# A change to a kernel

A Trainium2 kernel in Tile. Each change is traced through the code before it is run; then its result is given, and at the end why.

## The inputs

From the reference program:

~~~python
kernel_name = 'mk_adaln_ffn_d4_seqx_r4_0d8495'
~~~

The reference program's inputs, by name, type and shape:

~~~text
x: float32 [2, 1024, 256]
cond_1024: float32 [2, 256]
mask_SxS_bk0: bool [1024, 1024]
L0_cond_weight: float32 [256, 256]
L0_ffn_gate_w: float32 [256, 32]
L0_ffn_shared_gate_w: float32 [256, 512]
L0_ffn_shared_up_w: float32 [256, 512]
L0_ffn_shared_down_w: float32 [512, 256]
L0_ffn_routed_gate_w: float32 [32, 256, 512]
L0_ffn_routed_up_w: float32 [32, 256, 512]
L0_ffn_routed_down_w: float32 [32, 512, 256]
L1_cond_Wq: float32 [256, 256]
L1_cond_Wk: float32 [256, 256]
L1_cond_Wv: float32 [256, 256]
L1_cond_Wt: float32 [256, 256]
L1_cond_Wo: float32 [256, 256]
L1_ffn_sim_matrix: float32 [256, 16]
L1_ffn_gates: float32 [16]
L1_ffn_q_proj: float32 [16, 256, 128]
L1_ffn_k_proj: float32 [16, 256, 128]
L1_ffn_v_proj: float32 [16, 256, 128]
L1_ffn_o_proj: float32 [16, 128, 256]
L2_cond_W_router: float32 [8, 512]
L2_cond_router_bias: float32 [8]
L2_cond_s_w1: float32 [2, 512, 256]
L2_cond_s_w3: float32 [2, 512, 256]
L2_cond_s_w2: float32 [2, 256, 512]
L2_cond_r_w1: float32 [8, 256, 256]
L2_cond_r_w2: float32 [8, 256, 256]
L2_ffn_gate_W: float32 [8, 256]
L2_ffn_w1_e: float32 [8, 256, 1024]
L2_ffn_w3_e: float32 [8, 256, 1024]
L2_ffn_w2_e: float32 [8, 1024, 256]
L2_ffn_w1_s: float32 [8, 256, 128]
L2_ffn_w3_s: float32 [8, 256, 128]
L2_ffn_w2_s: float32 [8, 128, 256]
L3_cond_router_W: float32 [512, 8]
L3_cond_router_bias: float32 [8]
L3_cond_w1: float32 [256, 512]
L3_cond_w3: float32 [256, 512]
L3_cond_w2: float32 [512, 256]
L3_cond_W1e: float32 [8, 256, 256]
L3_cond_W2e: float32 [8, 256, 256]
L3_ffn_Wg: float32 [256, 16]
L3_ffn_W1: float32 [16, 256, 512]
L3_ffn_b1: float32 [16, 512]
L3_ffn_W2: float32 [16, 512, 256]
L3_ffn_b2: float32 [16, 256]
~~~

## The kernel

This version passes the check below. Parts that the changes do not touch are left out, as marked.

~~~python
from contextlib import ExitStack
from itertools import chain
import concourse.bass as bass
import concourse.tile as tile
from concourse import mybir
from concourse._compat import with_exitstack
from concourse.masks import make_identity
F32 = mybir.dt.float32
I32 = mybir.dt.int32
U32 = mybir.dt.uint32
U8 = mybir.dt.uint8
BF16 = mybir.dt.bfloat16
AF = mybir.ActivationFunctionType
ALU = mybir.AluOpType
AX = mybir.AxisListType
PSUM = bass.MemoryType.PSUM
DRAM = bass.MemoryType.DRAM
P = 128
D = 256
DR = D + 2
S = 1024
N = 2048
NT = N // P
# ... lines 24 to 29 stand in the diff
class Ctx:
    pass
class Ring:
    def __init__(self, t, n):
        self.t, self.n, self.i, self.held = t, n, 0, set()
    def take(self, m=1, hold=None):
        while self.i + m > self.n or self.held & set(range(self.i, self.i + m)):
            self.i = self.i + 1 if self.i + m < self.n else 0
        i, self.i = self.i, self.i + m
        if hold is not None:
            self.held |= set(range(i, i + m))
            hold += range(i, i + m)
        return self.t[:, i * 1024:(i + m) * 1024]
# ... lines 43 to 45 left out
class Sets:
    def __init__(self, t):
        self.t, self.c = t, {}
    def tile(self, shape, dtype, name, tag):
        i = self.c.get(tag, 0)
        self.c[tag] = i + 1
        j = 2 * ("ew1", "ew3", "ew2").index(tag) + i % 2
        ap = self.t[:, j * 2048:(j + 1) * 2048]
        if dtype != F32:
            ap = ap.bitcast(dtype)
        if len(shape) == 3:
            ap = ap.rearrange("p (a b) -> p a b", b=shape[2])
        return ap
# ... lines 59 to 65 stand in the diff
    make_identity(nc, k.ident)
    k.ones = cp.tile([P, P], F32, name="ones")
    nc.vector.memset(k.ones, 1.0)
    k.before = cp.tile([P, P], F32, name="before")
    nc.gpsimd.affine_select(out=k.before, in_=k.ones, compare_op=ALU.is_ge, fill=0.0,
                            base=-1, pattern=[[1, P]], channel_multiplier=-1)
# ... lines 72 to 76 left out
    nc.gpsimd.affine_select(out=k.hm, in_=k.ones[:, 0:8], compare_op=ALU.is_ge, fill=0.0,
                            base=0, pattern=[[-16, 8]], channel_multiplier=1)
    nc.gpsimd.affine_select(out=k.hm, in_=k.hm, compare_op=ALU.is_ge, fill=0.0,
                            base=15, pattern=[[16, 8]], channel_multiplier=-1)
    ii = k.zero.bitcast(I32)[:, 0:CAP]
    nc.gpsimd.iota(ii, pattern=[[1, CAP]], base=0, channel_multiplier=0)
    k.iota = cp.tile([P, CAP], F32, name="iota")
# ... lines 84 to 87 left out
    nc.gpsimd.iota(it, pattern=[[P, NT]], base=0, channel_multiplier=1)
    k.tok = cp.tile([P, NT], F32, name="tok")
# ... lines 90 to 108 left out
def _consts1(k, cp):
# ... lines 110 to 112 left out
    nc.gpsimd.affine_select(out=k.sel, in_=k.sel, compare_op=ALU.is_equal, fill=0.0,
                            base=0, pattern=[[-1, 16], [0, P]], channel_multiplier=1)
# ... lines 115 to 131 left out
    ixf = pool.tile([P, NT, 8], F32, name=name + "_ixf", tag="ixf")
# ... lines 133 to 138 left out
def _one_hot(k, pool, ixf, n, E, name, tag=None):
    oh = pool.tile([P, NT, E], F32, name=name, tag=tag or name)
# ... lines 141 to 150 left out
def _route(k, pool, psum, M, cum, E, T, nslots, nsets, name):
# ... lines 152 to 159 left out
    cs = pool.tile([P, E], F32, name=name + "_cs", tag="r_cs")
# ... lines 161 to 168 left out
    end = pool.tile([P, E], F32, name=name + "_end", tag="r_end")
    nc.vector.tensor_tensor_scan(end, k.ones[:, 0:E], nt, 0.0, ALU.mult, ALU.add)
    base = pool.tile([P, E], F32, name=name + "_base", tag="r_base")
    nc.vector.tensor_sub(base, end, nt)
    nc.vector.tensor_scalar_mul(base, base, float(T))
    pos = pool.tile([P, NT, E], F32, name=name + "_pos", tag="r_pos")
# ... lines 175 to 178 left out
    of = pool.tile([P, nslots], F32, name=name + "_of", tag="r_of")
# ... lines 180 to 187 left out
    eid = pool.tile([1, nslots], I32, name=name + "_eid", tag="r_eid")
    nc.vector.tensor_copy(eid, ef)
    used = pool.tile([1, 1], I32, name=name + "_used", tag="r_used")
    nc.vector.tensor_copy(used, end[0:1, E - 1:E])
    return pos, eid, of, used
def _rows_of(k, pool, oh, pos, E, name, tag=None):
    nc = k.nc
    t = pool.tile([P, NT, E], F32, name=name + "_w", tag="rt")
    nc.vector.tensor_mul(t, oh, pos)
    f = pool.tile([P, NT], F32, name=name + "_f", tag="r_f")
    nc.vector.tensor_reduce(f, t, AX.X, ALU.add)
# ... lines 199 to 204 stand in the diff
                                                              mybir.DependencyReason.DATA))
class Rows:
    def __init__(self, k, ap, zero):
        self.k, self.ap, self.n = k, ap, 0
        self.old, self.new, self.read = [], [], [i.ins.name for i in zero]
    def begin(self):
        self.n += 1
        self.old, self.new, self.read = self.read, [], []
    def scatter(self, rows, idx, ref=None, **end):
        k = self.k
        i = k.nc.gpsimd.indirect_dma_start(out=self.ap, out_offset=bass.IndirectOffsetOnAxis(ap=idx, axis=0),
                                           in_=rows, in_offset=None, **end)
        group = "%s%d" % (self.ap.tensor.name, self.n)
        k.tc.declare_no_dep(i.ins, group=group, reason="rows of their own")
# ... lines 219 to 223 left out
    def paced(self, rows, idxs):
        todo = [(rows[:, t, :], idx[:, t:t + 1]) for t in range(NT) for idx in idxs]
        return [lambda ref=None, a=a: self.scatter(*a, ref) for a in todo]
    def load(self, dst, src):
        i = self.k.nc.sync.dma_start(dst, src)
        _after(self.k, i, self.new)
        self.read.append(i.ins.name)
        return i
class Lead:
    def __init__(self, k, routing, at, per):
        self.k, self.at, self.per = k, at, per
        self.n, self.sends, self.made, self.late = 0, [], None, max(at)
        self.parts = routing(self)
        while 0 in self.at:
            self.part()
    def part(self):
        self.at = self.at[1:]
        next(self.parts, None)
# ... lines 242 to 247 stand in the diff
                    self.sends.pop(0)()
        elif self.n > self.late:
            for _ in range(min(self.per, len(self.sends))):
                self.sends.pop(0)(mul)
    def finish(self):
        while self.sends:
# ... lines 254 to 261 stand in the diff
    return k.nc.sync.dma_start(dst.rearrange("(p r) d -> p r d", p=P).rearrange("p (m r) d -> p m (r d)", r=n),
                               _bc(src.rearrange("p r d -> p (r d)"), 1, [P, m, n * d]))
def _token_major(k, psum, src, t, ref=None):
    ps = psum.tile([P, 2, P], F32, name="ps_tm", tag="t", bufs=2)
    for c in range(2):
        i = k.nc.tensor.transpose(ps[:, c, :], src[:, c, t * P:(t + 1) * P], k.ident)
        if ref is not None:
            _behind(k, i, ref)
    return ps.rearrange("p c d -> p (c d)")
def _channel_major(k, psum, rows, ref=None, made=None):
    ps = psum.tile([P, 2, P], F32, name="ps_cm", tag="t", bufs=2)
# ... lines 273 to 282 left out
        ps = psum.tile([E, 4, P], F32, name="ps_gt", tag="t", bufs=2)
# ... lines 284 to 287 left out
    ps = psum.tile([P, TB], F32, name="ps_sp", tag="sp", bufs=2)
    k.nc.tensor.matmul(ps, k.sel[0:E, e, :], GT[0:E, tb * TB:(tb + 1) * TB], start=True, stop=True)
    return ps
def _layer0(k):
    nc, A, XT, HT, Xt, Ht = k.nc, k.A, k.XT, k.HT, k.Xt, k.Ht
    E, F, T, NOV = 32, 512, P, 21
    C = 96
    NS = E * C // T
# ... lines 296 to 302 left out
    def weights(src):
        ws = [k.ring.take().rearrange("p (c f) -> p c f", f=f) for f in (F, F, D)]
        for w, n in zip(ws, ("L0_r1", "L0_r3", "L0_r2")):
            sent.append(nc.sync.dma_start(w, A[n][src].rearrange("o (c p) f -> p (o c) f", p=P)))
        return ws
    units = [k.R[:, i * 1024:(i + 1) * 1024] for i in (*range(5, 20), 0, 1)] + \
        [XT[:, c, h * 1024:(h + 1) * 1024] for c in range(2) for h in range(2)] + [HT[:, c, 0:1024] for c in range(2)]
    ws = [[None] * 3 for _ in range(E)]
    kinds = [("L0_r1", F), ("L0_r3", F), ("L0_r2", D)]
    todo = [(e, j) for e in range(E) for j in range(3)]
    def ahead(free, ref=None):
# ... lines 314 to 321 left out
        rp = ctx.enter_context(tc_pool(k, "l0r", 1))
        pool = ctx.enter_context(tc_pool(k, "l0p", 2))
        psum = ctx.enter_context(tc_pool(k, "l0ps", 4, PSUM))
        warm = psum.tile([P, 4, P], F32, name="warm0", tag="mm")
        for _ in range(4):
# ... lines 327 to 334 left out
        hold = []
# ... lines 336 to 367 left out
        def stream(t, mm=None):
# ... lines 369 to 396 left out
        got = []
        shared(0, lead)
        rows, eid, nov, end = got
# ... lines 400 to 402 left out
        slots = Slots(k, pool, psum, ref=sent[-1])
# ... lines 404 to 432 left out
    k.ring.i = 7
# ... lines 434 to 445 left out
        k.ring.held = set(held)
        slots = Slots(k, pool, psum)
# ... lines 448 to 459 left out
        k.ring.i, k.ring.held = free[0], set(free[1])
    def rest(clear=False):
# ... lines 462 to 505 left out
    oh = _one_hot(k, pool, ixf, 0, E, name + "_oh", "s_oh")
# ... lines 507 to 518 left out
    w = pool.tile([P, NT, E], F32, name=name + "_w", tag="rt")
# ... lines 520 to 522 left out
    cs = pool.tile([P, E], F32, name=name + "_cs", tag="s_cs")
# ... lines 524 to 530 left out
    end = pool.tile([P, E], F32, name=name + "_end", tag="s_end")
    nc.vector.tensor_tensor_scan(end, k.ones[:, 0:E], nt, 0.0, ALU.mult, ALU.add)
    base = pool.tile([P, E], F32, name=name + "_base", tag="s_base")
# ... lines 534 to 547 left out
    rows = keep.tile([P, NT], U32, name=name + "_rows", tag="s_rows")
# ... lines 549 to 589 left out
    nc, A = k.nc, k.A
# ... lines 591 to 599 left out
        mm = pool.tile([P, S], U8, name="l1_mm", bufs=2)
# ... lines 601 to 610 left out
    nc.tensor.matmul(pd, k.ones, d1, start=True, stop=True)
# ... lines 612 to 654 left out
        E = 16
# ... lines 656 to 696 left out
    nc, (_, row) = k.nc, _layer1_sums(k)
# ... lines 698 to 702 left out
    nc, XT, Xt = k.nc, k.XT, k.Xt
    E, w = 16, k.w1
# ... lines 705 to 710 left out
        last = i
# ... lines 712 to 714 left out
        for _ in range(n):
# ... lines 716 to 748 left out
            ps = psum.tile([P, TB], F32, name=name, tag="mm")
# ... lines 750 to 862 left out
        hi = _inv_sqrt(nc, pool, hn, [P, 2], "s_hi")
# ... lines 864 to 868 left out
        ixf = pool.tile([P, 2, 8], F32, name="s_ixf")
# ... lines 870 to 938 left out
        col, rows = _layer1_sums(k)
# ... lines 940 to 942 left out
        W1, W3, _ = k.l2
# ... lines 944 to 971 left out
    nc, A, XT, HT = k.nc, k.A, k.XT, k.HT
# ... lines 973 to 1099 left out
    nc, A, XT, HT = k.nc, k.A, k.XT, k.HT
    E = 16
# ... lines 1102 to 1231 left out
def _logits(k, psum, pool, src, w, E, name, dst, func=None, bias=None):
    nc = k.nc
    ps = psum.tile([P, TB], F32, name="ps_lt", tag="mm")
# ... lines 1235 to 1243 left out
        nc.scalar.activation(lt, ps, func, bias=bias)
# ... lines 1245 to 1248 left out
def _behind(k, inst, ref):
    k.tc.add_manual_dep(inst.ins, ref.ins.name,
                        mybir.DependencyInfo(mybir.DependencyClass.NoSync,
                                             mybir.DependencyReason.SCHED_ONLY))
def _warm(k, psum, ref, n, **tile):
    ps = psum.tile([P, TB], F32, name="warm", **(tile or {"tag": "mm"}))
    for _ in range(n):
# ... lines 1256 to 1258 left out
        ref = i
    return ref
def _shared(k, pool, psum, X, tb, W1, W3, W2, nf, hook=None, mid=None):
    nc = k.nc
    cols = slice(tb * TB, (tb + 1) * TB)
    po = [psum.tile([P, 2, D], F32, name="spo%d" % i, tag="o", bufs=2) for i in range(2)]
    mul = None
    def end(f, a, mul, ref):
        for g in range(4):
            mm = nc.tensor.matmul(po[g // 2][:, g % 2, :], a[:, g * P:(g + 1) * P], W2[:, f, :],
                                  start=f == 0 and g % 2 == 0, stop=f == nf - 1,
                                  skip_group_check=True)
            if ref is not None:
                _behind(k, mm, ref)
        if hook:
            hook(f, mul, mm)
# ... lines 1275 to 1278 left out
        for ps, W in ((pg, W1), (pu, W3)):
# ... lines 1280 to 1289 left out
        mul = nc.vector.tensor_mul(a, sg, pu)
# ... lines 1291 to 1295 left out
    cols = slice(0, TB)
    po = [psum.tile([P, 2, D], F32, name="spo%d" % i, tag="o", bufs=2) for i in range(2)]
    todo, last = [], []
# ... lines 1299 to 1301 left out
        for ps, W in ((pg, W1), (pu, W3)):
# ... lines 1303 to 1308 left out
        mul = nc.vector.scalar_tensor_tensor(g, u, bias[:, 2 + n // 4, 0:1], g, ALU.add, ALU.mult)
# ... lines 1310 to 1315 left out
    for n, (f, a, mul) in enumerate(todo):
# ... lines 1317 to 1323 left out
def _back(k, psum, src, dst, t, ref=None):
    ps = psum.tile([P, 2, P], F32, name="ps_bk", tag="t", bufs=2)
# ... lines 1326 to 1331 left out
class Combine:
    def __init__(self, k, pool, psum, rows, dst, dstT, per, lead, nf):
        self.k, self.pool, self.psum, self.rows = k, pool, psum, rows
        self.dst, self.dstT, self.per, self.lead, self.nf = dst, dstT, per, lead, nf
        self.added, self.put = 0, 0
    def add(self, t, ref=None):
# ... lines 1338 to 1343 left out
        self.added = t + 1
# ... lines 1345 to 1355 left out
    def finish(self):
        for t in range(self.added, NT):
            self.add(t)
        for t in range(self.put, NT):
            i = _back(self.k, self.psum, self.dst, self.dstT, t)
        return i
def _name_rows(k, rows, ixf, base):
    k.nc.vector.tensor_scalar_add(rows[:, :, D], k.tok2, float(base))
    k.nc.vector.tensor_copy(rows[:, :, D + 1], ixf[:, :, 0])
class Tokens:
    def __init__(self, k, pool, psum, gate, dst, dstT, nf, next=None):
        self.k, self.pool, self.psum, self.gate = k, pool, psum, gate
        self.dst, self.dstT, self.next = dst, dstT, next
# ... lines 1369 to 1380 stand in the diff
                i = k.nc.vector.tensor_scalar_mul(d, y[:, n, :], g)
            else:
                i = k.nc.vector.scalar_tensor_tensor(d, y[:, n, :], g, d, ALU.mult, ALU.add)
            if ref is not None:
                _behind(k, i, ref)
        self.added = t + 1
    def back(self, t, ref=None):
        _back(self.k, self.psum, self.dst, self.dstT, t, ref)
        self.put = t + 1
    def hook(self, f, mul, mm):
        h, self.h = self.h, self.h + 1
        mul = self.mul = mul or self.mul
# ... lines 1393 to 1399 left out
    def pair(self):
        for t in range(self.added, min(self.added + 2, NT)):
            self.add(t)
        for t in range(self.put, self.added):
            self.back(t)
    def finish(self):
        while self.put < NT:
            self.pair()
def _slot_weights(k, eid, i, sets, E):
    nc, ns = k.nc, len(sets)
    e = nc.sync.value_load(eid[0:1, i:i + 1], min_val=0, max_val=E)
    new = {} if i < ns else {"cond": e < E}
    e = nc.s_assert_within(e, 0, E - 1, skip_runtime_bounds_check_because="at E the load is skipped")
    for t, a in sets[i % ns]:
        nc.sync.dma_start(t, a[bass.ds(e, 1)].rearrange("o (c p) f -> p (o c) f", p=P), **new)
    return [t for t, _ in sets[i % ns]]
# ... lines 1416 to 1424 stand in the diff
                _behind(self.k, self.load, self.ref)
    def rows(self, i, made=None):
        k, nc, pool = self.k, self.k.nc, self.pool
        self.fetch(i)
# ... lines 1429 to 1435 stand in the diff
            self.dst[i] = pool.tile([P, 1], U32, name="sdst", bufs=5)
            j = nc.vector.scalar_tensor_tensor(self.dst[i], xs[:, D:D + 1], -float(self.base), n,
                                               ALU.add, ALU.add)
# ... lines 1439 to 1451 stand in the diff
        self.turn(lo)
    def stage(self, insts):
        for i in insts:
            if self.last is not None:
                _behind(self.k, i, self.last)
        self.last = insts[-1]
    def fetch(self, i):
        if i < self.hi:
            self.slots.fetch(i)
    def turn(self, i):
        if i < self.hi:
            made = []
# ... lines 1464 to 1470 stand in the diff
        self.close()
        part = next(p)
        while part is not None:
            self.stage(part)
            self.part = part
            part = next(p)
        self.old = i, p
    def close(self):
        if self.old:
            i, p = self.old
            self.stage(next(p))
            self.slots.put(i, next(p))
            self.old = None
# ... lines 1484 to 1503 left out
        a = pool.tile([P, 4 * nh, P], F32, name="fa")
# ... lines 1505 to 1523 left out
class Split:
    def __init__(self, k, pool, psum, slots, F, hi):
        self.k, self.pool, self.psum, self.slots, self.F, self.n = k, pool, psum, slots, F, F // P
        self.hi = hi
        self.xT, self.last, self.old = {}, None, None
# ... lines 1529 to 1532 left out
        self.last = insts[-1]
    def product(self, name, xT, cols, j):
        ps = self.psum.tile([P, self.F], F32, name=name, tag="mm")
# ... lines 1536 to 1539 left out
    def turn(self, a):
        n, nc = self.n, self.k.nc
        pt = self.psum.tile([P, n, P], F32, name="fpt", tag="mm")
        self.stage([nc.tensor.transpose(pt[:, f, :], a[:, f * P:(f + 1) * P], self.k.ident)
                    for f in range(n)])
        aT = self.pool.tile([P, n, P], F32, name="faT", tag="fa")
        nc.vector.tensor_copy(aT[:, 0:n // 2], pt[:, 0:n // 2])
        nc.scalar.copy(aT[:, n // 2:], pt[:, n // 2:])
        return aT
    def end(self, i, aT, cols):
        n, nc = self.n, self.k.nc
        po = self.psum.tile([P, D], F32, name="fpo", tag="o", bufs=2)
        self.stage([nc.tensor.matmul(po[r, :], aT[:, f, r], w[2][:, f, :], start=f == 0,
                                     stop=f == n - 1, skip_group_check=True)
                    for f in range(n) for r, w in cols])
        y = self.pool.tile([P, D], F32, name="ys", bufs=4)
        nc.scalar.copy(y, po)
        self.slots.put(i, y)
    def slot(self, i, cols):
# ... lines 1559 to 1568 left out
        a = pool.tile([P, self.F], F32, name="fa", tag="sa")
        mul = nc.vector.tensor_mul(a, sg, pu)
# ... lines 1571 to 1575 left out
    def rows(self, i):
        if i >= self.hi:
            return
        for n in range(i, min(i + 3 if i else 4, self.hi)):
            self.slots.fetch(n)
        made = []
        self.xT[i] = self.slots.rows(i, made)
        self.stage(made)
    def finish(self):
        self.end(*self.old)
def _cond_moe(k, name, wr, bias, W1, W3, W2, nf, hold, R1, R2, gate_mult, final, lead, most, next=None):
    nc, A, XT, HT, Xt, Ht = k.nc, k.A, k.XT, k.HT, k.Xt, k.Ht
    rp, pool, psum = k.rp, k.pool, k.psum
# ... lines 1589 to 1597 stand in the diff
        _logits(k, psum, rp, XT, w, E, name, s, AF.Sigmoid, k.small[wr, "b"])
# ... lines 1599 to 1614 stand in the diff
        big = rp.tile([P, NT], F32, name=name + "_big", tag="big")
        nc.vector.tensor_single_scalar(big, den, 1e-9, ALU.is_gt)
        nc.vector.tensor_scalar_add(den, den, 1e-9)
        nc.vector.reciprocal(den, den)
        nc.vector.tensor_mul(den, den, big)
        nc.vector.tensor_scalar(big, big, -0.5, 0.5, ALU.mult, ALU.add)
        gate = []
        for n in range(2):
            nc.vector.tensor_mul(oh[n], oh[n], s)
            g = rp.tile([P, NT], F32, name=name + "_g%d" % n, tag="g%d" % n)
            nc.vector.tensor_reduce(g, oh[n], AX.X, ALU.add)
            nc.vector.tensor_mul(g, g, den)
            nc.vector.tensor_add(g, g, big)
# ... lines 1628 to 1633 stand in the diff
        else:
            po = _shared(k, pool, psum, XT, tb, W1, W3, W2, nf, hook, mid)
        for i in range(2):
            t = tb * 4 + i * 2
            if added():
                nc.vector.scalar_tensor_tensor(Ht[:, t:t + 2, :], po[i], final, Ht[:, t:t + 2, :],
# ... lines 1640 to 1646 stand in the diff
        lead_.hook(f, mul, mm)
    for tb in range(lead):
# ... lines 1649 to 1657 stand in the diff
    used = nc.values_load(used[0:1, 0:1], min_val=0, max_val=NS)
    slots(0, most)
# ... lines 1660 to 1667 stand in the diff
    c.there = NT
    k.ring.drop(hold)
    if next:
        next.finish(c)
    else:
        c.finish()
def _shared_pieces(k, F, hold):
    m = F // 512
    W1, W3 = (k.ring.take(m, hold).rearrange("p (c f) -> p c f", f=F) for _ in range(2))
    return W1, W3, k.ring.take(m, hold).rearrange("p (c f) -> p c f", f=D)
def _shared_loads(k, ws, *names):
    for w, n in zip(ws, names):
        _wload(k.nc, w, k.A[n])
def _shared_weights(k, n1, n3, n2, F, hold):
    ws = _shared_pieces(k, F, hold)
# ... lines 1683 to 1686 left out
def _layer2_ffn(k):
    nc, A, XT, HT, Xt, Ht = k.nc, k.A, k.XT, k.HT, k.Xt, k.Ht
    rp, pool, psum = k.rp, k.pool, k.psum
    E, F, T, NS, base = 8, 1024, P, 39, 4096
    hold = []
    shw = _shared_weights(k, "L2_w1s", "L2_w3s", "L2_w2s", F, hold)
    gw = k.small["L2_gw"]
    sets = []
# ... lines 1695 to 1698 left out
    def routing(lead):
        lg = rp.tile([P, NT, E], F32, name="l2f_lg", tag="lg")
        _logits(k, psum, rp, HT, gw, E, "l2f", lg)
        m8, ixf = _top(nc, rp, lg, E, "l2f")
        _name_rows(k, k.Hr, ixf, base)
        oh = [_one_hot(k, rp, ixf, n, E, "l2f_oh%d" % n, "oh%d" % n) for n in range(2)]
        M = rp.tile([P, NT, E], F32, name="l2f_M", tag="M")
# ... lines 1706 to 1708 left out
        pos, eid, of, used = _route(k, rp, psum, M, cum, E, T, NS, len(sets), "l2f")
        rows = [_rows_of(k, rp, oh[n], pos, E, "l2f_rows%d" % n, "rows%d" % n) for n in range(2)]
        k.x.begin()
        lead.sends = k.x.paced(k.Hr, rows)
# ... lines 1713 to 1718 left out
        gate = []
# ... lines 1720 to 1725 left out
        lead.made = gate, eid, of, used
# ... lines 1727 to 1732 left out
    lead = Lead(k, routing, (2, 4), 2)
    for tb in range(3):
        shared(tb, lead.hook)
    gate, eid, of, used = lead.finish()
    k.t.begin()
    by = Slots(k, pool, psum, of, base)
    def slots(lo, hi):
        series = Series(k, by, lo, hi)
# ... lines 1741 to 1754 left out
    k.ring.drop(hold)
    k.l3_hold = []
    k.l3 = _shared_weights(k, "L3_s1", "L3_s3", "L3_s2", 512, k.l3_hold)
    c.finish()
class Last:
    E, F = 16, 512
    K, PARTS = P, 32
    def __init__(self, k):
        self.k, E = k, self.E
# ... lines 1764 to 1772 stand in the diff
        self.val = rp.tile([P, NT], F32, name="l3f_val")
        self.z = rp.tile([P, 4, 2, self.K], BF16, name="l3f_z")
        self.cum = rp.tile([P, NT + 1, E], F32, name="l3f_cum")
        self.acc = rp.tile([P, NT, 7], F32, name="l3f_acc")
        self.ids = rp.tile([P, NT, 2, E], BF16, name="l3f_ids")
# ... lines 1778 to 1790 stand in the diff
        nc.vector.memset(self.acc, 0.0)
        for t in range(NT):
            c = sum((q + 1) * TB - max(t * P, q * TB) for q in range(t // 4, NB) if self.on_act(t))
            c -= P * sum(self.on_act(u) for u in range(4 * (t // 4) + 4) if u <= t)
            nc.gpsimd.memset(self.acc[:, t, 4:5], float(c))
        nc.vector.memset(self.z, 0.0)
        for side, at, v in ((0, self.E, 1.0), (1, self.E, -1.0)):
            nc.vector.memset(self.z[:, :, side, at:at + 1], v)
        for i in range(3):
            nc.vector.memset(self.z[:, :, 0, self.PARTS + 2 * i:self.PARTS + 2 * i + 1], 1.0)
            nc.vector.memset(self.z[:, :, 1, self.PARTS + 2 * i + 1:self.PARTS + 2 * i + 2], -1.0)
        nc.vector.memset(self.cum[:, 0, :], 0.0)
        nc.vector.tensor_scalar(self.down, k.iota[:, 0:self.E], -1.0, float(self.E), ALU.mult, ALU.add)
        nc.vector.tensor_scalar_add(self.th, k.iota[:, 0:NT], 1.0)
        nc.sync.dma_start(k.hx[:, D:2 * D].rearrange("(t p) d -> p t d", p=P), k.Xt)
        self.weights()
    def on_act(self, t):
        return t % 2 == 1
    def sides(self, q):
# ... lines 1810 to 1817 stand in the diff
        ts, cols = slice(4 * q, 4 * q + 4), slice(q * TB, (q + 1) * TB)
        got = {}
        def behind(i, ref):
# ... lines 1821 to 1827 stand in the diff
                    i = nc.tensor.matmul(ps[32 * j:32 * j + 32, :], k.small["L3_Wg"][:, c, :],
                                         k.HT[:, c, (4 * q + j) * P:(4 * q + j + 1) * P],
                                         start=c == 0, stop=c == 1, skip_group_check=True)
                    behind(i, mm)
            lt = got["lt"] = pool.tile([P, P], F32, name="l3f_lt")
            nc.scalar.copy(lt, ps)
        def top(mul, mm):
            pl = psum.tile([P, 4, 32], F32, name="l3f_pl", tag="mm")
            i = nc.tensor.transpose(pl.rearrange("p j r -> p (j r)"), got["lt"], k.ident)
            behind(i, mm)
# ... lines 1838 to 1851 left out
        def rows(mul, mm):
            oh, z, v, n = self.oh[:, ts, :], self.z, self.val[:, ts], self.PARTS
# ... lines 1854 to 1882 left out
        def beats(t):
            def unit(mul, mm):
                lo = max(t * P, q * TB)
                own = t >= 4 * q
                n = (q + 1) * TB - lo
                d = psum.tile([P, TB], F32, name="l3f_d", tag="mm")
                left, right = self.sides(t // 4)[0], self.sides(q)[1]
                i = nc.tensor.matmul(d[:, 0:n], left[:, (t % 4) * P:(t % 4 + 1) * P], right[:, TB - n:TB],
                                     start=True, stop=not own, skip_group_check=True)
                behind(i, mm)
# ... lines 1893 to 1899 stand in the diff
                                         accum_out=to)
                else:
                    i = nc.vector.scalar_tensor_tensor(w[:, 0:n], d[:, 0:n], 0.0,
# ... lines 1903 to 1939 stand in the diff
        nc.vector.tensor_reduce(rank, self.acc, AX.X, ALU.add)
        rank16 = k.rp.tile([P, NT], BF16, name="l3f_rank16")
        nc.vector.tensor_scalar_mul(rank16, rank, 0.5)
        ps = k.psum.tile([P, 2, 2, E], F32, name="l3f_pi", tag="t", bufs=2)
        for h in range(2):
            A = k.pool.tile([P, 8, CAP], BF16, name="l3f_A", tag="fa")
            nc.vector.tensor_tensor(A, _bc(k.iota16, 1, [P, 8, CAP]),
                                    _bc(rank16[:, 8 * h:8 * h + 8], 2, [P, 8, CAP]), ALU.is_equal)
# ... lines 1948 to 1953 left out
        self.src, self.dst, _ = self.numbers(ps[:, 0], E, "")
# ... lines 1955 to 1960 left out
        self.ref = _warm(k, k.psum, ref, 10)
        s, d, made = self.numbers(pg, 4, "g")
        self.src, self.dst = ([t[:, i:i + 1] for t, n in ((a, E), (b, 4)) for i in range(n)]
                              for a, b in ((self.src, s), (self.dst, d)))
# ... lines 1965 to 1974 left out
    def numbers(self, ps, n, name):
# ... lines 1976 to 1980 left out
        src = k.rp.tile([P, n], U32, name="l3f_src" + name)
# ... lines 1982 to 1984 left out
        dst = k.rp.tile([P, n], U32, name="l3f_dst" + name)
        return src, dst, nc.vector.tensor_copy(dst, t[2])
    def run(self):
        k, nc, E, F = self.k, self.k.nc, self.E, self.F
        pool, psum, b1 = k.pool, k.psum, k.small["L3_b1"]
        X = k.HT.rearrange("p c n -> p (c n)").rearrange("p (b f) -> p b f", f=2 * D)
# ... lines 1991 to 1993 left out
        def fetch(n):
            if n < len(order):
                i = order[n]
                at[i] = X[:, (n + 4) % 8, :]
                _gather(k, at[i], k.hx, self.src[i])
        def end(i, po, b2):
            y = pool.tile([P, D], F32, name="ys", bufs=4)
            nc.vector.tensor_tensor(y, po, b2, ALU.add)
            nc.vector.tensor_tensor(y, y, at[i][:, D:2 * D], ALU.add)
            s = nc.gpsimd.indirect_dma_start(
                out=k.out, out_offset=bass.IndirectOffsetOnAxis(ap=self.dst[i], axis=0),
                in_=y, in_offset=None, bounds_check=N - 1, oob_is_err=False)
            k.tc.declare_no_dep(s.ins, group="out", reason="rows of their own")
            k.tc.add_to_no_dep_group("out", s.ins)
            _after(k, s, self.outs)
# ... lines 2009 to 2023 left out
        def group(i, xT):
            ws = self.w[4 * i:4 * i + 4]
# ... lines 2026 to 2050 left out
        for n, i in enumerate(order):
            xT = pool.tile([P, 2, P], F32, name="xsT", bufs=3)
            nc.vector.tensor_copy(xT, _channel_major(k, psum, at[i], self.ref))
            if i < E:
                end(i, slot(i, xT), self.b2[:, i, :])
            else:
                end(i, group(i - E, xT), self.b2g[:, i - E, :])
                for e in range(4 * (i - E), 4 * (i - E) + 4):
                    k.ring.drop(self.w[e][2])
                self.weights()
# ... lines 2061 to 2067 stand in the diff
        return k.tc.tile_pool(name=name, bufs=bufs)
    return k.tc.tile_pool(name=name, bufs=bufs, space=space)
@with_exitstack
def kernel_body(ctx: ExitStack, tc: tile.TileContext, A, out):
    k = Ctx()
    k.tc, k.nc, k.A, k.out = tc, tc.nc, A, out
    nc = k.nc
    k.cp = ctx.enter_context(tc.tile_pool(name="const", bufs=1))
    mp = ctx.enter_context(tc.tile_pool(name="main", bufs=1))
    k.XT = mp.tile([P, 2, N], F32, name="XT")
    k.HT = mp.tile([P, 2, N], F32, name="HT")
    k.acc = mp.tile([P, NT * DR], F32, name="ACC")
    k.ACC = k.acc[:, 0:2 * N].rearrange("p (c s) -> p c s", s=N)
    k.Xr = mp.tile([P, NT, DR], F32, name="Xt")
    k.Xt = k.Xr[:, :, 0:D]
    k.R = mp.tile([P, 20 * 1024], F32, name="ring")
    k.ring = Ring(k.R, 20)
    k.sets = Sets(k.R)
    k.Hr = k.acc.rearrange("p (t d) -> p t d", d=DR)
    k.Ht = k.Hr[:, :, 0:D]
    k.zero = k.Hr[:, NT - 1, :]
    k.zeros = k.Hr[:, NT - 4:, :]
    _consts(k)
    dp = ctx.enter_context(tc.tile_pool(name="rows", bufs=1, space=DRAM))
# ... lines 2092 to 2097 stand in the diff
        _layer0(k)
    k.rp = ctx.enter_context(tc.tile_pool(name="route", bufs=1))
    k.psum = ctx.enter_context(tc.tile_pool(name="ps", bufs=4, space=PSUM))
    with tc.tile_pool(name="work", bufs=2) as k.pool:
# ... lines 2102 to 2158 left out
def kernel(**inputs):
# ... lines 2160 to 2165 left out
    arrays, A = {}, {}
    for name, a in _arrays({n: _np.asarray(v) for n, v in inputs.items()}).items():
        a = _np.ascontiguousarray(a)
        arrays[f"in_{name}"] = a
        A[name] = nc.dram_tensor(f"in_{name}", a.shape, _mybir.dt.from_np(a.dtype), kind="ExternalInput").ap()
# ... lines 2171 to 2175 left out
~~~

## The check

Each version is built for the chip and then run in the instruction-level simulator with its race detector on. The run must end, and the outputs must be finite and agree with the reference within bounds. A version can fail by a data race, a semaphore race, a deadlock, NaN or inf, wrong values, a read of memory that it has not written, or a refusal by the build. The simulator fills memory that was never written with NaN and refuses most reads of bytes that still belong to an earlier tile. Tile gives a tile its slot at its first write; tiles of one tag take their slots in the order in which the code first writes them, while other ready work may be reordered; a deadlock over slots is found when the kernel is built.

## Change 1, to the kernel above

~~~diff
--- before.py
+++ after.py
@@ -24,6 +24,7 @@
 TB = 512
 NB = N // TB
 CAP = 160
+FAR = 12
 NONE = 65536.0
 BIG = 3.4028234663852886e38
 OFF = 3.3895313892515355e38
@@ -59,7 +60,7 @@
 def _bc(ap, axis, shape):
     return ap.unsqueeze(axis).to_broadcast(shape)
 def _wload(nc, t, src):
-    nc.sync.dma_start(t, src.rearrange("(c p) f -> p c f", p=P))
+    return nc.sync.dma_start(t, src.rearrange("(c p) f -> p c f", p=P))
 def _consts(k):
     nc, cp = k.nc, k.cp
     k.ident = cp.tile([P, P], F32, name="ident")
@@ -199,6 +200,59 @@
     u = pool.tile([P, NT], U32, name=name, tag=tag or name)
     nc.vector.tensor_copy(u, f)
     return u
+def _split_rows(k, pool, oh, pos, E, name):
+    nc = k.nc
+    f = pool.tile([P, 2, NT], F32, name=name + "_pf")
+    for n in range(2):
+        t = pool.tile([P, NT, E], F32, name=name + "_w%d" % n, tag="rt")
+        nc.vector.tensor_mul(t, oh[n], pos)
+        nc.vector.tensor_reduce(f[:, n, :], t, AX.X, ALU.add)
+    u = pool.tile([P, 2, NT], U32, name=name + "_pu")
+    nc.vector.tensor_copy(u, f)
+    r = pool.tile([P, 2, NT], U32, name=name + "_pr")
+    nc.vector.tensor_single_scalar(r, u, P - 1, ALU.bitwise_and)
+    nc.vector.tensor_single_scalar(u, u, 7, ALU.logical_shift_right)
+    r16 = pool.tile([P, 2 * NT], BF16, name=name + "_r16")
+    s16 = pool.tile([P, 2 * NT], BF16, name=name + "_s16")
+    nc.vector.tensor_copy(r16, r.rearrange("p n t -> p (n t)"))
+    nc.vector.tensor_copy(s16, u.rearrange("p n t -> p (n t)"))
+    return r16, s16
+def _by_place(k, pool, r16, s16, nslots, room, name):
+    nc = k.nc
+    room = room.bitcast(BF16)
+    A = room[:, 0:2 * NT * P].rearrange("p (i r) -> p i r", r=P)
+    B = room[:, 2 * NT * P:2 * NT * (P + 2 * nslots)].rearrange("p (i c s) -> p i c s", c=2, s=nslots)
+    for i in range(0, 2 * NT, NT // 2):
+        w = slice(i, i + NT // 2)
+        nc.vector.tensor_tensor(A[:, w], _bc(k.iota16[:, 0:P], 1, [P, NT // 2, P]),
+                                _bc(r16[:, w], 2, [P, NT // 2, P]), ALU.is_equal)
+    for n in range(2):
+        w = slice(n * NT, n * NT + NT)
+        nc.vector.tensor_tensor(B[:, w, 1], _bc(k.iota16[:, 0:nslots], 1, [P, NT, nslots]),
+                                _bc(s16[:, w], 2, [P, NT, nslots]), ALU.is_equal)
+        nc.vector.tensor_tensor(B[:, w, 0], B[:, w, 1], _bc(k.th16, 2, [P, NT, nslots]), ALU.mult)
+        nc.vector.tensor_scalar_mul(B[:, w, 1], B[:, w, 1], k.lo[:, n:n + 1])
+    return A, B
+def _tokens_of(k, pool, psum, A, B, nslots, ref, name):
+    nc = k.nc
+    ps = psum.tile([P, 2, nslots], F32, name=name + "_pi", tag="mm")
+    for i in range(2 * NT):
+        mm = nc.tensor.matmul(ps.rearrange("p c s -> p (c s)"), A[:, i], B[:, i].rearrange("p c s -> p (c s)"),
+                              start=i == 0, stop=i == 2 * NT - 1)
+        _behind(k, mm, ref)
+        ref = mm
+    lo, n, a, z = (pool.tile([P, nslots], F32, name=name + "_n%d" % i) for i in range(4))
+    src, dst = (pool.tile([P, nslots], U32, name=name + x) for x in ("_src", "_dst"))
+    nc.vector.tensor_copy(lo, ps[:, 1, :])
+    nc.vector.tensor_scalar(z, ps[:, 0, :], 0.0, NONE, ALU.is_equal, ALU.mult)
+    nc.vector.scalar_tensor_tensor(a, ps[:, 0, :], float(P), lo, ALU.mult, ALU.add)
+    nc.vector.tensor_single_scalar(n, lo, float(P), ALU.is_ge)
+    nc.vector.scalar_tensor_tensor(a, n, -float(P), a, ALU.mult, ALU.add)
+    nc.vector.tensor_scalar(a, a, -float(P), 0.0, ALU.add, ALU.max)
+    nc.vector.tensor_copy(src, a)
+    nc.vector.scalar_tensor_tensor(n, a, 2.0, n, ALU.mult, ALU.add)
+    nc.vector.tensor_tensor(dst, n, z, ALU.add)
+    return src, dst
 def _after(k, inst, names):
     for n in names:
         k.tc.add_manual_dep(inst.ins, n, mybir.DependencyInfo(mybir.DependencyClass.Sync,
@@ -242,6 +296,7 @@
     def hook(self, f, mul, mm):
         self.n += 1
         if self.n in self.at:
+            self.mm = mm
             self.part()
             if not self.at:
                 for _ in range(min(self.per, len(self.sends))):
@@ -254,8 +309,8 @@
             self.sends.pop(0)()
         return self.made
 def _gather(k, rows, src, idx):
-    k.nc.gpsimd.indirect_dma_start(out=rows, out_offset=None, in_=src,
-                                   in_offset=bass.IndirectOffsetOnAxis(ap=idx, axis=0))
+    return k.nc.gpsimd.indirect_dma_start(out=rows, out_offset=None, in_=src,
+                                          in_offset=bass.IndirectOffsetOnAxis(ap=idx, axis=0))
 def _zero_rows(k, dst, src):
     n, d = src.shape[1], dst.shape[1]
     m = dst.shape[0] // P // n
@@ -1369,12 +1424,12 @@
         self.h = self.added = self.put = self.there = 0
         self.done = None
         self.mul = None
-        self.by = [0, 0, 1, 3, 4, 6, 7, 9, 10, 12, 13, 15, 16, 16, 16, 16] if nf == 8 else \
-                  [0, 0, 2, 4, 6, 8, 10, 12]
+        self.by = [0, 0, 1, 3, 4, 6, 7, 9, 10, 12, 13, 15, 16, 16, 16, 16] if not next else \
+                  [0, 0, 2, 4, 6, 8, 10, 12, 14, 16, 16, 16, 16, 16, 16, 16]
     def add(self, t, ref=None):
         k, d = self.k, self.dst[:, t, :]
         y = self.pool.tile([P, 2, D], F32, name="yt", bufs=5)
-        k.t.load(y, k.tbuf[2 * t * P:2 * (t + 1) * P, :].rearrange("(p n) d -> p n d", n=2))
+        self.load = k.t.load(y, k.tbuf[2 * t * P:2 * (t + 1) * P, :].rearrange("(p n) d -> p n d", n=2))
         for n in range(2):
             g = self.gate[n][:, t:t + 1]
             if n == 0 and t >= self.there:
@@ -1416,9 +1471,15 @@
 class Slots:
     def __init__(self, k, pool, psum, of=None, base=0, ref=None):
         self.k, self.pool, self.psum, self.of, self.base, self.ref = k, pool, psum, of, base, ref
-        self.xs, self.dst = {}, {}
-    def fetch(self, i):
-        if i not in self.xs:
+        self.xs, self.dst, self.table = {}, {}, None
+    def fetch(self, i, ref=None):
+        if i not in self.xs and self.table:
+            rows, src, _ = self.table
+            self.xs[i] = rows[:, i % rows.shape[1], :]
+            g = _gather(self.k, self.xs[i], self.k.xrow, src[:, i:i + 1])
+            if ref is not None:
+                _after(self.k, g, [ref.ins.name])
+        elif i not in self.xs:
             self.xs[i] = self.pool.tile([P, DR], F32, name="xs", bufs=4)
             self.load = self.k.x.load(self.xs[i], self.k.xbuf[i * P:(i + 1) * P, :])
             if self.ref is not None:
@@ -1429,7 +1490,9 @@
         xs = self.xs.pop(i)
         xT = pool.tile([P, 2, P], F32, name="xsT", bufs=3)
         turned = nc.vector.tensor_copy(xT, _channel_major(k, self.psum, xs, made=made))
-        if self.of is not None:
+        if self.table:
+            self.dst[i] = self.table[2][:, i:i + 1]
+        elif self.of is not None:
             n = pool.tile([P, 1], F32, name="sn", bufs=3)
             j = nc.vector.tensor_tensor(n, xs[:, D + 1:D + 2], self.of[:, i:i + 1], ALU.not_equal)
             _behind(k, j, turned)
@@ -1439,13 +1502,13 @@
             _behind(k, j, turned)
         return xT
     def put(self, i, y):
-        if self.of is None:
+        if self.of is None and not self.table:
             self.k.nc.scalar.dma_start(self.k.ybuf[i * P:(i + 1) * P, :], y)
         else:
             self.k.t.scatter(y, self.dst.pop(i), bounds_check=2 * N - 1, oob_is_err=False)
 class Series:
-    def __init__(self, k, slots, lo, hi):
-        self.k, self.slots, self.hi = k, slots, hi
+    def __init__(self, k, slots, lo, hi, far=2):
+        self.k, self.slots, self.hi, self.far = k, slots, hi, far
         self.xT, self.last, self.old = {}, None, None
         self.fetch(lo)
         self.fetch(lo + 1)
@@ -1464,7 +1527,7 @@
             self.xT[i] = self.slots.rows(i, made)
             self.stage(made)
     def slot(self, i, products, weights):
-        self.fetch(i + 2)
+        self.fetch(i + self.far)
         p = products(self.xT.pop(i), *weights())
         self.turn(i + 1)
         self.stage(next(p))
@@ -1589,9 +1652,10 @@
     E, T, NS = 8, P, 39
     base = 0 if next else 8192
     w, rb = k.small[wr], k.small[bias]
-    sets = []
+    sets, room = [], []
     for i in range(4):
-        r = k.ring.take(1, hold).rearrange("p (n c f) -> p n c f", n=2, f=D)
+        room.append(k.ring.take(1, hold))
+        r = room[-1].rearrange("p (n c f) -> p n c f", n=2, f=D)
         sets.append([(r[:, 0], A[R1]), (r[:, 1], A[R2])])
     def routing(lead_):
         s = rp.tile([P, NT, E], F32, name=name + "_s", tag="s")
@@ -1599,16 +1663,21 @@
         sel = rp.tile([P, NT, E], F32, name=name + "_sel", tag="lg")
         nc.vector.tensor_tensor(sel, s, _bc(rb, 1, [P, NT, E]), ALU.add)
         _, ixf = _top(nc, rp, sel, E, name)
-        _name_rows(k, k.Xr, ixf, base)
+        if not next:
+            _name_rows(k, k.Xr, ixf, base)
         oh = [_one_hot(k, rp, ixf, n, E, name + "_oh%d" % n, "oh%d" % n) for n in range(2)]
         M = rp.tile([P, NT, E], F32, name=name + "_M", tag="M")
         nc.vector.tensor_add(M, oh[0], oh[1])
         cum = _running(k, rp, M, E, name)
         yield
         pos, eid, of, used = _route(k, rp, psum, M, cum, E, T, NS, len(sets), name)
-        rows = [_rows_of(k, rp, oh[n], pos, E, name + "_rows%d" % n, "rows%d" % n) for n in range(2)]
-        k.x.begin()
-        lead_.sends = k.x.paced(k.Xr, rows)
+        if next:
+            AB = _by_place(k, rp, *_split_rows(k, rp, oh, pos, E, name), NS,
+                           HT.rearrange("p c n -> p (c n)"), name)
+        else:
+            rows = [_rows_of(k, rp, oh[n], pos, E, name + "_rows%d" % n, "rows%d" % n) for n in range(2)]
+            k.x.begin()
+            lead_.sends = k.x.paced(k.Xr, rows)
         nc.vector.tensor_mul(M, M, s)
         den = rp.tile([P, NT], F32, name=name + "_den", tag="den")
         nc.vector.tensor_reduce(den, M, AX.X, ALU.add)
@@ -1628,6 +1697,11 @@
             nc.vector.tensor_scalar_mul(g, g, gate_mult * final)
             gate.append(g)
         lead_.made = gate, eid, of, used
+        if next:
+            yield
+            src, dst = _tokens_of(k, rp, psum, *AB, NS, lead_.mm, name)
+            by.table = HT.rearrange("p c n -> p (c n)").rearrange("p (b f) -> p b f", f=D), src, dst
+            lead_.sends = [lambda ref=None, i=i: by.fetch(i, ref) for i in range(FAR)]
     def shared(tb, hook=None, mid=None, added=lambda: False):
         if nf == 8 and tb == 0:
             po = _shared_first(k, pool, psum, XT, W1, W3, W2, hook)
@@ -1640,7 +1714,8 @@
                                                ALU.mult, ALU.add)
             else:
                 nc.scalar.activation(Ht[:, t:t + 2, :], po[i], AF.Copy, scale=final)
-    lead_ = Lead(k, routing, *((1, 7), 2) if nf == 8 else ((1, 3), 4))
+    by = Slots(k, pool, psum, None, base)
+    lead_ = Lead(k, routing, *((1, 7), 2) if nf == 8 else ((1, 3, 5), 3))
     def hook(f, mul, mm):
         if k.late and lead_.n >= 6:
             k.late.pop(0)(mul)
@@ -1649,9 +1724,10 @@
         shared(tb, hook)
     gate, eid, of, used = lead_.finish()
     k.t.begin()
-    by = Slots(k, pool, psum, of, base)
+    if not next:
+        by.of = of
     def slots(lo, hi):
-        series = Series(k, by, lo, hi)
+        series = Series(k, by, lo, hi, FAR if next else 2)
         for i in range(lo, hi):
             series.slot(i, _gelu_products(k, pool, psum), lambda: _slot_weights(k, eid, i, sets, E))
         series.close()
@@ -1660,8 +1736,9 @@
     with k.tc.If(used > most):
         slots(most, NS)
     if next:
+        next.room = [w for r in room for w in (r.bitcast(BF16)[:, i * TB:(i + 1) * TB] for i in range(4))]
         next.begin()
-    c = Tokens(k, pool, psum, gate, Ht, HT, nf, next)
+    c = Tokens(k, pool, psum, gate, Ht, HT, nf * (NB - lead), next)
     for tb in range(lead, NB):
         c.there = tb * 4
         shared(tb, c.hook, c.hook, lambda: c.added >= tb * 4 + 4)
@@ -1764,9 +1841,19 @@
         rp = k.rp
         self.w = []
         self.parts = [self.chunk(q) for q in range(NB)]
-        self.plan = {5: [0], 6: [0], 7: [0, 1]}
+        self.plan = {5: [0], 6: [0], 7: [0, 1], 8: [1, 0, 0], 9: [1, 2, 0, 0], 10: [2, 1, 1], 11: [2, 1, 1],
+                     12: [1, 1, 1, 1], 13: [2] * 4, 14: [2] * 4, 15: [2] * 4}
+        self.pend, self.beat = [], 0
         k.iota16 = rp.tile([P, CAP], BF16, name="iota16")
         k.nc.vector.tensor_copy(k.iota16, k.iota)
+        k.th16 = rp.tile([P, NT], BF16, name="th16")
+        k.nc.vector.tensor_scalar_add(k.th16, k.iota[:, 0:NT], 1.0)
+        k.lo = rp.tile([P, 2], F32, name="lo")
+        k.nc.vector.tensor_copy(k.lo[:, 0:1], k.tok[:, 0:1])
+        k.nc.vector.tensor_scalar_add(k.lo[:, 1:2], k.tok[:, 0:1], float(P))
+        for q in range(NB):
+            k.nc.sync.dma_start(k.xrow[q * TB:(q + 1) * TB, :].rearrange("(t p) d -> p t d", p=P),
+                                k.Xt[:, 4 * q:4 * q + 4, :])
         k.one16 = rp.tile([P, P], BF16, name="one16")
         k.nc.vector.memset(k.one16, 1.0)
         self.oh = rp.tile([P, NT, E], F32, name="l3f_oh")
@@ -1778,13 +1865,15 @@
         self.down = rp.tile([P, E], F32, name="l3f_down")
         self.th = rp.tile([P, NT], F32, name="l3f_th")
         self.outs = []
-    def weights(self):
+    def weights(self, ref=None):
         k = self.k
         while len(self.w) < self.E and k.ring.n - len(k.ring.held) >= 2:
             hold = []
             W1, W2 = (k.ring.take(1, hold).rearrange("p (c f) -> p c f", f=f) for f in (self.F, D))
             for w, n in ((W1, "L3_W1"), (W2, "L3_W2")):
-                _wload(k.nc, w, k.A[n][len(self.w)])
+                i = _wload(k.nc, w, k.A[n][len(self.w)])
+                if ref is not None:
+                    _behind(k, i, ref)
             self.w.append((W1, W2, hold))
     def begin(self):
         k, nc = self.k, self.k.nc
@@ -1810,8 +1899,14 @@
         x = self.k.HT[0:self.K, 0, q * TB:(q + 1) * TB].bitcast(BF16)
         return x[:, 0:TB], x[:, TB:2 * TB]
     def at(self, h, mul, mm):
+        self.end(mul, mm)
         for q in self.plan.get(h, ()):
             self.parts[q].pop(0)(mul, mm)
+    def end(self, mul, mm):
+        pend, self.pend, i = self.pend, [], None
+        for p in pend:
+            i = p(mul, mm) or i
+        return i
     def chunk(self, q):
         k, nc, E = self.k, self.k.nc, self.E
         pool, psum = k.pool, k.psum
@@ -1821,7 +1916,7 @@
             if ref is not None:
                 _behind(k, i, ref)
         def logits(mul, mm):
-            nc.sync.dma_start(k.hx[cols, 0:D].rearrange("(t p) d -> p t d", p=P), k.Ht[:, ts, :])
+            nc.scalar.dma_start(k.hx[cols, 0:D].rearrange("(t p) d -> p t d", p=P), k.Ht[:, ts, :])
             ps = psum.tile([P, P], F32, name="l3f_pt", tag="mm")
             for c in range(2):
                 for j in range(4):
@@ -1893,7 +1988,11 @@
                 if own:
                     nc.tensor.matmul(d[:, 0:P], k.ident16, k.not16, start=False, stop=True,
                                      skip_group_check=True)
-                w = pool.tile([P, TB], BF16, name="l3f_b", tag="xs", bufs=4)
+                if q < NB - 1:
+                    w = self.room[self.beat % len(self.room)]
+                    self.beat += 1
+                else:
+                    w = pool.tile([P, TB], BF16, name="l3f_b", tag="xs", bufs=4)
                 to = self.acc[:, t, q:q + 1]
                 if self.on_act(t):
                     nc.scalar.activation(w[:, 0:n], d[:, 0:n], AF.Sign, bias=k.minus, scale=2.0 ** 30,
@@ -1903,37 +2002,48 @@
                                                        k.two.to_broadcast([P, n]), ALU.is_gt, ALU.mult,
                                                        accum_out=to)
                     behind(i, mul)
-                if t == 0:
-                    got["cs"] = psum.tile([P, TB], F32, name="l3f_cs", tag="o", bufs=2)
-                nc.tensor.matmul(got["cs"][:, TB - n:TB], k.one16, w[:, 0:n], start=t == 0,
-                                 stop=t == 4 * q + 3, skip_group_check=True)
-                if t == 4 * q + 3:
-                    less = pool.tile([1, TB], F32, name="l3f_less", tag="fa")
-                    nc.scalar.activation(less, got["cs"][0:1, :], AF.Copy, scale=-1.0)
+                ws = got.setdefault("ws", [])
+                ws.append((t, n, w))
+                def total(mul, mm):
+                    for t, n, w in ws:
+                        if t == 0:
+                            got["cs"] = psum.tile([P, TB], F32, name="l3f_cs",
+                                                  **(dict(tag="mm") if q < NB - 1 else dict(tag="o", bufs=2)))
+                        i = nc.tensor.matmul(got["cs"][:, TB - n:TB], k.one16, w[:, 0:n], start=t == 0,
+                                             stop=t == 4 * q + 3, skip_group_check=True)
+                        behind(i, mm)
+                    ws.clear()
+                    if t == 4 * q + 3:
+                        got["less"] = pool.tile([1, TB], F32, name="l3f_less", tag="fa")
+                        nc.scalar.activation(got["less"], got["cs"][0:1, :], AF.Copy, scale=-1.0)
+                        self.pend.append(turn)
+                def turn(mul, mm):
                     ps = psum.tile([P, 4], F32, name="l3f_pc", tag="t", bufs=2)
                     for j in range(4):
-                        i = nc.tensor.matmul(ps[:, j:j + 1], less[:, j * P:(j + 1) * P], k.ones[0:1, 0:1],
-                                         start=True, stop=True, skip_group_check=True)
+                        i = nc.tensor.matmul(ps[:, j:j + 1], got["less"][:, j * P:(j + 1) * P],
+                                             k.ones[0:1, 0:1], start=True, stop=True, skip_group_check=True)
+                        behind(i, mm)
                     nc.vector.tensor_copy(self.acc[:, ts, 6], ps)
                     return i
+                if q == NB - 1 or t == 4 * q + 3:
+                    self.pend.append(total)
             return unit
         return [logits, top, rows] + [beats(t) for t in range(4 * q + 4)]
     def finish(self, c):
         k, nc, E = self.k, self.k.nc, self.E
         self.b2 = k.XT.rearrange("p c n -> p (c n)").rearrange("p (e f) -> p e f", f=D)
         for e in range(E):
-            nc.sync.dma_start(self.b2[:, e, :], k.A["L3_b2"][e:e + 1].to_broadcast([P, D]))
-        self.weights()
-        p0, p1, p2, p3 = self.parts
-        todo = [c.pair, c.pair, p1[0:1], p2[0:1], p3[0:1], p0, p2[1:2], p1[1:2], p3[1:2], p1[2:], p2[2:3],
-                p3[2:3], p2[3:], p3[3:]]
-        ref = None
-        for x in todo:
-            if callable(x):
-                x()
-            else:
-                for p in x:
-                    ref = p(None, None) or ref
+            i = nc.sync.dma_start(self.b2[:, e, :], k.A["L3_b2"][e:e + 1].to_broadcast([P, D]))
+            _behind(k, i, c.load)
+        assert c.added == NT
+        c.pair()
+        ref = self.end(None, None)
+        self.weights(c.load)
+        for p in self.parts:
+            while p:
+                p.pop(0)(None, None)
+                ref = self.end(None, None) or ref
+        ref = self.end(None, None) or ref
         ref = _warm(k, k.psum, ref, 6)
         assert c.put == NT
         rank = k.rp.tile([P, NT], F32, name="l3f_rank")
@@ -2061,7 +2171,7 @@
             fetch(n + 5)
 def _layer3(k):
     last = Last(k)
-    _cond_moe(k, "l3c", "L3_wr", "L3_rb", *k.l3, k.l3_hold, "L3_r1", "L3_r2", 1.0, 1.0 / 3.0, 3, 37, last)
+    _cond_moe(k, "l3c", "L3_wr", "L3_rb", *k.l3, k.l3_hold, "L3_r1", "L3_r2", 1.0, 1.0 / 3.0, 2, 37, last)
     last.run()
 def tc_pool(k, name, bufs, space=None):
     if space is None:
@@ -2092,6 +2202,7 @@
     k.xbuf = dp.tile([47 * P, DR], F32, name="xbuf")
     k.tbuf = dp.tile([2 * N, D], F32, name="tbuf")
     k.ybuf = dp.tile([47 * P, D], F32, name="ybuf")
+    k.xrow = dp.tile([N, D], F32, name="xrow")
     k.hx = dp.tile([N, 2 * D], F32, name="hx")
     with ExitStack() as l1:
         k.pre = l1.enter_context(tc_pool(k, "l1pre", 1))
~~~

### Trace

Step 1. Hunks in order.
- `FAR = 12` is a new constant, and `_wload` returns its DMA.
- `_split_rows`, `_by_place` and `_tokens_of` are new: small tiles in the route pool, room in HT, one PSUM tile of tag "mm".
- `Lead.hook` keeps `self.mm`. `_gather` returns its DMA.
- `Tokens` chooses `by` by `next` and keeps `self.load`.
- `Slots` gains `table`, and `Series` gains `far`.
- `_cond_moe` with `next` routes by matmul, takes tables from HT, gathers from `xrow`, and uses Lead at (1, 3, 5).
- `Last` gets a longer `plan`, `pend`, `th16`, `lo` and writes of `xrow`. Its logits store moves to the scalar queue. Beats write into `room`, and totals are deferred.
- `finish` is rewritten, `lead` goes from 3 to 2, and `xrow` is a DRAM tile.

Step 2. HT room. HT has 2·2048 fp32, which is 8192 bf16 per partition. `A` takes 32·128 = 4096. `B` ends at 32·(128+78) = 6592. It fits. All of A (four chunks of 8) and both halves of B are written before the matmuls, so nothing unwritten is read.

Step 3. Are the values exact? The products hold t+1 ≤ 16 and p + 128n ≤ 255. The one-hots compare r ≤ 127 and s ≤ 38. All of these are exact in bf16, and PSUM sums in fp32. For token t·128+p and choice n, `a` = (t+1)·128 + p + 128n; the `n` line takes 128n off, and `-float(P)` with max gives the token. `dst` = 2·token + n, which matches `"(p n) d -> p n d"` in `Tokens.add`. An empty row gives ps = 0, so src = 0 and dst = 65536, above the bound 2N-1, and it is dropped. `tok[:, 0]` is p from the iota with channel multiplier 1. Values agree.

Step 4. Operand legality. Each vector instruction in `_tokens_of` takes one PSUM input (`ps[:, 0, :]`, with `lo` already in SBUF). The Trainium skill's PSUM page lets VectorE take at most one tensor from there. The matmul output is 78 columns, inside one bank; one group is open, with `start` only at i = 0. The and/shift act on U32; the vector state page states that raw-bit mode is exact for these.

Step 5. Lead with at (1, 3, 5) and per 3. Two blocks of 4 give hooks 1 to 8. Hook 1 reaches the first yield, hook 3 builds A and B, and hook 5 runs `_tokens_of` with `lead_.mm` just set. Sends go out 3 at hook 5 and 3 each at 6, 7, 8: twelve in all. `made` was set before the second yield. `by` exists before `Lead` runs any part. Without `next` the generator has one yield and at = (1, 7), as before.

Step 6. Can a gather overwrite live rows? There are 16 blocks of 256 fp32. Slot 0 fetches 12 and slot 4 fetches 16 into block 0, which `rows(0)` transposed at the start of the series. Slot 24 fetches 36; slot 25 asks for 37, refused by `i < self.hi`. The If then gathers 37 and 38 into blocks 5 and 6, last used by 21 and 22. Block 0 also covers A, whose matmuls precede the gather in code. All are slices of one tracked tile, so Tile orders them.

Step 7. Who writes `xrow`? The four DMAs in `Last.__init__`, run before `_cond_moe`, cover 4·512 = 2048 rows from Xt. `xrow` is a tile of the DRAM pool, accessed without any no-dep declaration, so the gather waits for the stores. `rows` only needs 256 columns per gathered row, and xT has two halves of 128.

Step 8. Tokens with lead 2. For tb = 2, `there` = 8, and hooks 0 to 7 bring `by` to 12. Tokens 8 to 11 are then first written by `tensor_scalar_mul`, and `added()` is 12 ≥ 12, so `po` is added. For tb = 3, `there` = 12 and `by` gives 14, 16; at the end 16 ≥ 16. `assert c.added == NT` agrees. The body of `Tokens.hook` that places `add`, `back` and `next.at` is left out; chunk 2's logits at h = 9 need columns 8 to 11 put by then. The printed lists allow it: chunk 0 wants 4 at h = 5, chunk 1 wants 8 at h = 7, and 12 at h = 9 keeps the same lag of two entries in `by`. This stays a doubt, not a fault.

Step 9. Plan counts. Chunk 0 has 7 parts: h5, h6, h7, two at h8, two at h9. Chunk 1 has 11: h7, h8, h9, two at h10, two at h11, four at h12. Chunk 2 has 15: h9, h10, h11, then 4+4+4. No list runs empty. Chunk 2's rows come at h11, ahead of its first beat at h13, and chunk 1's rows at h9 precede its beats.

Step 10. Beat rooms. Four ring pieces of 2048 bf16 give 16 rooms. Chunk 0 uses 0–3, chunk 1 uses 4–11, chunk 2 uses 12–15 then 0–7. Chunk 0 is totalled at h10 and chunk 1 at the start of h13, before h14 rewrites rooms 4–7. Chunk 2 keeps 12 live of 16. The pieces stay held until `k.ring.drop(hold)`; in `finish` the chunk 2 total is traced before `self.weights(c.load)` loads into them, so the load waits on the reads.

Step 11. Does `total` misuse `t`? Its loop makes `t` local; after the loop it is the last t, and `ws` is non-empty. For q < 3 only t = 4q+3 queues it. For q = 3 each unit is followed by `end`. `turn` is appended to the fresh `self.pend`; the last one is run by the `end` after the loop, so acc column 6 is filled for all chunks and `ref` is an instruction.

Step 12. Slot deadlock? Each new "mm" tile (`l3f_cs`, `_pi`) is written and evacuated in one call. `less` on "fa" is consumed by the next `end`. For q = 3, `w` on "xs" is consumed by the following `end`. All `_behind` edges point to earlier instructions, and those on `c.load` join DMAs of one sync queue. No cycle appears in the printed code.

Step 13. Space. The route pool grows by under 2 KiB per partition. The total cannot be formed from the printed lines.

Step 14. Weighing. No printed line gives a fault. The riskiest new access is the gather into HT over A, B and earlier rows; the line `self.xs[i] = rows[:, i % rows.shape[1], :]` with `FAR` 12 under 16 blocks closes it. The remaining risk is the unseen hook order for chunk 2's logits and the unsummed space. The forecast is a pass.

Verdict before the run: it passes the check (chance of passing: 80 in 100).

### Result

The version passed the check.

## Why change 1 passed

A near version produced NaN or inf:

~~~text
NonfiniteError: ring_65 has 135 nan elements, 0.20599365234375%
~~~

From that version to this one:

~~~diff
--- before.py
+++ after.py
@@ -2036,8 +2036,8 @@
             i = nc.sync.dma_start(self.b2[:, e, :], k.A["L3_b2"][e:e + 1].to_broadcast([P, D]))
             _behind(k, i, c.load)
-        self.weights(c.load)
         assert c.added == NT
         c.pair()
         ref = self.end(None, None)
+        self.weights(c.load)
         for p in self.parts:
             while p:
~~~

The place most likely to break is near the start of `Last.finish`. For q < 3 the beats now write bf16 windows of `room`, which is ring memory, and their sums are deferred. Chunk 2's twelve beats run at h13 to h15 in rooms 12 to 15, then 0 to 7. Its `total` joins `self.pend` only with t = 11 at h15, so no later hook runs it. Before `next.finish(c)`, `k.ring.drop(hold)` has freed those pieces, so `weights` may take them.

The line that keeps this right is `ref = self.end(None, None)` ahead of `self.weights(c.load)`: the matmuls read the windows first, and the weight loads are then ordered behind them.

The near version traced the loads first. Tile keeps dependencies in code order, so there was no race: `total` read fp32 weights as bf16. The message fits: 135 at 0.20599365234375% is 65536 elements, one 128 by 512 window. Half of those are low halves of fp32 words, and about one in 256 of 32768, some 128, would have an all-ones exponent. The message does not name the instruction, so that pairing is likely. The rule comes from the code and the message: the last read of borrowed ring bytes must be traced before the load that refills them.

On a chip. No chip run of this version is shown, and a pass in the simulator leaves that open.

The trace in hindsight. Step 10 decided it: "the chunk 2 total is traced before `self.weights(c.load)`" is exactly what the near version lacked. Step 14 nevertheless ranked the gather into HT as the riskiest access.

One detail of step 10 is false: "before h14 rewrites rooms 4–7". Chunk 2's beats are numbers 12 to 23, so h13 writes rooms 12 to 15, h14 writes 0 to 3 and h15 writes 4 to 7. The conclusion stands, since chunk 0 is totalled at h10 and chunk 1 at h13. Step 4 is also loose: the copy into `lo` reads `ps[:, 1, :]`, and several later instructions read no PSUM. None reads more than one PSUM tensor, so its conclusion stands.

Step 8 rested on the left-out body of `Tokens.hook`, and step 13 on a space total that could not be formed. The pass settles both for the build and the simulator only.

To carry over. When a change defers reads of scratch borrowed from a ring, find the call that runs the last deferred read and check that it is traced before any load that may take the released pieces.
